# A change to a kernel

A Trainium2 kernel in Tile for eight cores. Each change is traced through the code before it is run; then its result is given, and at the end why.

## The inputs

From the reference program:

~~~python
kernel_name = 'mk_sandwich_d1_jaxref_r4_604cac'
~~~

The reference program's inputs, by name, type and shape, before any split over the cores:

~~~text
L0_attn_x: bfloat16 [8, 512, 256]
L0_attn_log_A_real: bfloat16 [256, 64]
L0_attn_A_imag: bfloat16 [256, 64]
L0_attn_C_re: bfloat16 [256, 64]
L0_attn_C_im: bfloat16 [256, 64]
L0_attn_log_dt: bfloat16 [256]
L0_attn_D: bfloat16 [256]
L0_attn_ln_w: bfloat16 [256]
L0_attn_ln_b: bfloat16 [256]
L0_ffn_ln_g: bfloat16 [256]
L0_ffn_ln_b: bfloat16 [256]
L0_ffn_rW: bfloat16 [256, 8]
L0_ffn_rb: bfloat16 [8]
L0_ffn_W1: bfloat16 [8, 256, 512]
L0_ffn_b1: bfloat16 [8, 512]
L0_ffn_W2: bfloat16 [8, 512, 256]
L0_ffn_b2: bfloat16 [8, 256]
~~~

## The kernel

This version passes the check below.

~~~python
import contextlib
import numpy as np
import ml_dtypes
from concourse import bass, mybir
F32 = mybir.dt.float32
BF16 = mybir.dt.bfloat16
ALU = mybir.AluOpType
ACT = mybir.ActivationFunctionType
GROUPS = [list(range(8))]
CORES = ("core_a", "core_b", "hbm")
EPS = 1e-5
TWO_PI = 2.0 * np.pi
MAGIC = float(1.5 * 2**23)
def input_shard_spec():
    h = (CORES, None)
    return {
        "L0_attn_x": (CORES, None, None),
        "L0_attn_log_A_real": h,
        "L0_attn_A_imag": h,
        "L0_attn_C_re": h,
        "L0_attn_C_im": h,
        "L0_attn_log_dt": (CORES,),
        "L0_attn_D": (CORES,),
    }
def _bf(a):
    return np.ascontiguousarray(a).astype(ml_dtypes.bfloat16)
def _fwd(pos):
    f = np.arange(128)[None, :].astype(np.float64)
    re = np.cos(TWO_PI * f * pos / 256)
    im = -np.sin(TWO_PI * f * pos / 256)
    im[:, 0] = np.cos(np.pi * pos[:, 0])
    return np.concatenate([re, im], axis=1)
def _c0():
    c = np.zeros((128, 84))
    c[:32, 0:32] = np.eye(32)
    c[:, 32:48] = 32.0 * np.arange(16)
    c[:, 48] = 1.0
    c[:, 49:81] = np.arange(32)
    return _bf(c)
def _cdft():
    m = np.arange(128)[:, None].astype(np.float64)
    f = m
    mt = m.T
    g1 = 2 * np.cos(TWO_PI * f * mt / 256) / 256
    g1[0] = 1.0 / 256
    g2 = -g1
    g2[0] = np.cos(np.pi * mt[0]) / 256
    g3 = -2 * np.sin(TWO_PI * f * mt / 256) / 256
    g3[0] = 0
    return _bf(np.concatenate([_fwd(m), g1, g2, g3, np.eye(128)], axis=1))
def _cph():
    b = np.arange(32)[:, None].astype(np.float64)
    c = np.zeros((64, 4, 256))
    for o in range(4):
        c[:32, o] = _fwd(128.0 + 32 * o + b)
        c[32:, o] = _fwd(32.0 * o + b)
    return _bf(c.reshape(64, 1024))
def kernel(tc, ins, outs):
    nc = tc.nc
    V, S, G, T = nc.vector, nc.scalar, nc.gpsimd, nc.tensor
    I = {k.replace("L0_attn_", "a_").replace("L0_ffn_", "f_"): v for k, v in ins.items()}
    out = outs[0]
    c0_d = nc.inline_tensor(_c0(), name="c0t")
    cd_d = nc.inline_tensor(_cdft(), name="cdft")
    cp_d = nc.inline_tensor(_cph(), name="cph")
    with (
        tc.sbuf_pool(name="sb", bufs=1) as sb,
        tc.sbuf_pool(name="wk", bufs=2) as wk,
        tc.psum_pool(name="psA", bufs=3) as psA,
        tc.psum_pool(name="psB", bufs=2) as psB,
        tc.psum_pool(name="psC", bufs=2) as psC,
        tc.psum_pool(name="psY", bufs=1) as psY,
    ):
        def pa(shape, dt=F32, name="pa"):
            return psA.tile(shape, dt, name=name, tag="A")
        def pb(shape, dt=F32, name="pb"):
            return psB.tile(shape, dt, name=name, tag="B")
        def py(shape, dt=F32, name="py"):
            return psY.tile(shape, dt, name=name, tag="Y")
        def pc(shape, dt=F32, name="pc"):
            return psC.tile(shape, dt, name=name, tag="C")
        def st(shape, dt=F32, name="t"):
            return sb.tile(shape, dt, name=name, tag=name)
        prm = [st([32, 64], BF16, f"prm{i}") for i in range(4)]
        c0 = st([128, 84], BF16, "c0")
        ldt = st([128, 16], BF16, "ldt")
        x = st([128, 4, 256], BF16, "x")
        dd = st([64, 32], BF16, "dd")
        cd = st([128, 768], BF16, "cd")
        cp = st([64, 4, 256], BF16, "cp")
        nc.gpsimd.dma_start(
            out=ldt[:], in_=I["a_log_dt"][:].rearrange("(g d) -> g d", g=2).unsqueeze(1).to_broadcast([2, 64, 16])
        )
        nc.sync.dma_start(out=prm[0][:], in_=I["a_log_A_real"][:, :])
        nc.scalar.dma_start(out=c0[:], in_=c0_d[:, :])
        nc.sync.dma_start(out=prm[1][:], in_=I["a_A_imag"][:, :])
        nc.sync.dma_start(out=prm[2][:], in_=I["a_C_re"][:, :])
        nc.sync.dma_start(out=prm[3][:], in_=I["a_C_im"][:, :])
        nc.gpsimd.dma_start(out=x[:], in_=I["a_x"][0].rearrange("(c p) h -> p c h", p=128))
        nc.sync.dma_start(out=cd[:], in_=cd_d[:, :])
        nc.sync.dma_start(out=cp[:], in_=cp_d[:, :].rearrange("p (o f) -> p o f", o=4))
        nc.sync.dma_start(out=dd[32:33, :], in_=I["a_D"][:].unsqueeze(0))
        lnw = st([128, 256], BF16, "lnw")
        lnb = st([128, 256], BF16, "lnb")
        nc.sync.dma_start(out=lnw[:], in_=I["a_ln_w"][:].partition_broadcast(128))
        nc.sync.dma_start(out=lnb[:], in_=I["a_ln_b"][:].partition_broadcast(128))
        bt = st([36, 128], BF16, "bt")
        nc.sync.dma_start(out=bt[0:32, :], in_=I["f_b1"][:, :].rearrange("e (j p) -> (e j) p", p=128))
        nc.sync.dma_start(out=bt[32:34, :], in_=I["f_ln_g"][:].rearrange("(k p) -> k p", p=128))
        nc.sync.dma_start(out=bt[34:36, :], in_=I["f_ln_b"][:].rearrange("(k p) -> k p", p=128))
        b2 = st([8, 256], BF16, "b2")
        nc.sync.dma_start(out=b2[:], in_=I["f_b2"][:, :])
        rw = st([128, 2, 8], BF16, "rw")
        nc.sync.dma_start(out=rw[:], in_=I["f_rW"][:, :].rearrange("(k p) e -> p k e", p=128))
        rb = st([128, 8], BF16, "rb")
        nc.sync.dma_start(out=rb[:], in_=I["f_rb"][:].partition_broadcast(128))
        w = st([128, 8, 2048], BF16, "w")
        w1 = w[:, :, 0:1024].rearrange("p e (k f) -> p e k f", k=2)
        w2 = w[:, :, 1024:2048].rearrange("p e (j h) -> p e j h", j=4)
        first = 5
        def weights(lo, hi):
            for e in range(lo, hi):
                nc.sync.dma_start(out=w1[:, e], in_=I["f_W1"][e].rearrange("(k p) f -> p k f", p=128))
                nc.sync.dma_start(out=w2[:, e], in_=I["f_W2"][e].rearrange("(j p) h -> p j h", p=128))
        weights(0, first)
        id32 = c0[0:32, 0:32]
        fa = cd[:, 0:256]
        g1, g2, g3, ident = (cd[:, 256 + 128 * i : 384 + 128 * i] for i in range(4))
        halfpi = st([128, 1], name="halfpi")
        V.memset(halfpi[:], TWO_PI / 4)
        mhalf = st([128, 4], name="mhalf")
        V.memset(mhalf[:], -0.5)
        dum = st([128, 4], name="dum")
        order = contextlib.ExitStack()
        ET = mybir.EngineType
        order.enter_context(tc.manual_schedule(engines={ET.DVE, ET.Activation, ET.Pool}))
        S.activation(dum[:, 0:1], halfpi[:], ACT.Exp)
        def stats(src, name, n):
            mv = st([128, n, 2], name=name + "mv")
            for i in range(n):
                s6 = wk.tile([128, 6], F32, name=name + "s6", tag="s6", bufs=8)
                V.bn_stats(s6[:], src(i))
                V.bn_aggr(mv[:, i, :], s6[:])
            return mv
        last_pow = [None]
        def rsq(mv, name, n, scale=1.0, eps=EPS):
            r = st([128, n], name=name + "r")
            ve = st([128, n], name=name + "ve")
            V.tensor_scalar(ve[:], mv[:, :, 1], scale, eps, ALU.mult, ALU.add)
            last_pow[0] = G.tensor_tensor(r[:], ve[:], mhalf[:, 0:n], ALU.pow)
            return r
        pT = pc([128, 4, 16], name="pT")
        pT2 = pc([128, 4, 16], name="pT2")
        for i in range(4):
            for g in range(2):
                T.matmul(
                    (pT if i < 2 else pT2)[64 * g : 64 * g + 64, i, :],
                    lhsT=prm[i][:],
                    rhs=id32[:, 16 * g : 16 * g + 16],
                    start=True,
                    stop=True,
                )
        dt = st([128, 16], name="dt")
        S.activation(dt[:], ldt[:], ACT.Exp)
        ea = st([128, 16], name="ea")
        S.activation(ea[:], pT[:, 0, :], ACT.Exp)
        u = st([128, 16], name="u")
        V.scalar_tensor_tensor(u[:], pT[:, 1, :], 1.0 / TWO_PI, dt[:], ALU.mult, ALU.mult)
        dre = st([128, 16], name="dre")
        V.scalar_tensor_tensor(dre[:], ea[:], -1.0, dt[:], ALU.mult, ALU.mult)
        idx = c0[:, 32:81].unsqueeze(1).to_broadcast([128, 16, 49])
        t = st([128, 16, 49], name="tph")
        V.tensor_tensor(t[:], u[:].unsqueeze(2).to_broadcast([128, 16, 49]), idx, ALU.mult)
        ra = st([128, 16, 49], name="ra")
        G.tensor_tensor(ra[:], dre[:].unsqueeze(2).to_broadcast([128, 16, 49]), idx, ALU.mult)
        c4 = st([128, 3, 16], name="c4")
        V.tensor_copy(c4[:, 0, :], pT[:, 1, :])
        V.tensor_copy(c4[:, 1:3, :], pT2[:, 2:4, :])
        aimc, cr, ci = (c4[:, i, :] for i in range(3))
        E = st([128, 16, 49], name="E")
        S.activation(E[:], ra[:], ACT.Exp)
        S.activation(dum[:, 1:2], E[:, 0, 0:1], ACT.Sin)
        rr = st([128, 16, 49], name="rr")
        V.tensor_scalar(rr[:], t[:], MAGIC, None, ALU.add)
        f = st([128, 16, 49], name="f")
        V.scalar_tensor_tensor(f[:], rr[:], MAGIC, t[:], ALU.subtract, ALU.subtract)
        af = st([128, 16, 49], name="af")
        V.scalar_tensor_tensor(af[:], f[:], -1.0, f[:], ALU.mult, ALU.max)
        cs = st([128, 2, 16, 49], name="cs")
        S.activation(cs[:, 1], f[:], ACT.Sin, scale=-TWO_PI * (1 - 1e-6))
        S.activation(cs[:, 0], af[:], ACT.Sin, bias=halfpi[:], scale=-TWO_PI * (1 - 1e-6))
        S.activation(dum[:, 2:3], cs[:, 0, 0, 0:1], ACT.Gelu)
        a2 = st([128, 2, 16], name="a2")
        G.tensor_tensor(a2[:, 0, :], ea[:], ea[:], ALU.mult)
        G.tensor_tensor(a2[:, 1, :], aimc, aimc, ALU.mult)
        q = st([128, 4, 16], name="q")
        G.tensor_tensor(q[:, 0, :], ci, aimc, ALU.mult)
        G.tensor_tensor(q[:, 1, :], cr, ea[:], ALU.mult)
        G.tensor_tensor(q[:, 2, :], ci, ea[:], ALU.mult)
        G.tensor_tensor(q[:, 3, :], cr, aimc, ALU.mult)
        den = st([128, 16], name="den")
        G.tensor_tensor(den[:], a2[:, 0, :], a2[:, 1, :], ALU.add)
        qq = st([128, 2, 16], name="qq")
        G.tensor_tensor(qq[:, 0, :], q[:, 0, :], q[:, 1, :], ALU.subtract)
        G.tensor_tensor(qq[:, 1, :], q[:, 2, :], q[:, 3, :], ALU.add)
        inv = st([128, 16], name="inv")
        V.reciprocal(inv[:], den[:])
        qr = st([128, 16], name="qr")
        V.scalar_tensor_tensor(qr[:], qq[:, 0, :], 2.0, inv[:], ALU.mult, ALU.mult)
        qi = st([128, 16], name="qi")
        V.scalar_tensor_tensor(qi[:], qq[:, 1, :], -2.0, inv[:], ALU.mult, ALU.mult)
        mv1 = st([128, 4, 2], name="mv1")
        def xstats(cs_):
            for c in cs_:
                s6 = wk.tile([128, 6], F32, name="s6", tag="s6", bufs=8)
                V.bn_stats(s6[:], x[:, c, :])
                V.bn_aggr(mv1[:, c, :], s6[:])
        xstats((0,))
        ecs = st([128, 2, 16, 17], name="ecs")
        R = st([128, 2, 16, 2, 32], BF16, "R")
        for c, eng in ((1, V), (0, G)):
            V.tensor_tensor(ecs[:, c], cs[:, c, :, 0:17], E[:, :, 0:17], ALU.mult)
            eng.tensor_tensor(R[:, c, :, 0], cs[:, c, :, 17:49], E[:, :, 17:49], ALU.mult)
            S.copy(R[:, c, :, 1], R[:, c, :, 0])
        nr = ecs[:, 0, :, 16:17].rearrange("p h o -> p (h o)")
        ni = ecs[:, 1, :, 16:17].rearrange("p h o -> p (h o)")
        al = st([128, 4, 16], name="al")
        V.tensor_tensor(al[:, 1, :], ni, qi[:], ALU.mult)
        V.tensor_tensor(al[:, 3, :], ni, qr[:], ALU.mult)
        V.scalar_tensor_tensor(al[:, 0, :], nr, 1.0, qr[:], ALU.subtract, ALU.mult)
        V.scalar_tensor_tensor(al[:, 2, :], nr, 1.0, qi[:], ALU.subtract, ALU.mult)
        ab = st([128, 2, 16], name="ab")
        V.tensor_tensor(ab[:, 0, :], al[:, 0, :], al[:, 1, :], ALU.subtract)
        V.tensor_tensor(ab[:, 1, :], al[:, 2, :], al[:, 3, :], ALU.add)
        m1 = st([128, 2, 16, 16], name="m1")
        m2 = st([128, 2, 16, 16], name="m2")
        for i, m in enumerate((m1, m2)):
            V.tensor_tensor(
                m[:], ecs[:, :, :, 0:16], ab[:, i, :].unsqueeze(1).unsqueeze(3).to_broadcast([128, 2, 16, 16]), ALU.mult
            )
        L = st([128, 2, 16, 16], BF16, "L")
        V.tensor_tensor(L[:, 0], m1[:, 0], m2[:, 1], ALU.subtract)
        V.scalar_tensor_tensor(L[:, 1], m1[:, 1], -1.0, m2[:, 0], ALU.mult, ALU.subtract)
        xstats((1, 2, 3))
        r1 = rsq(mv1, "n1", 4)
        x1 = st([128, 4, 256], BF16, "x1")
        def xnorm(cs_):
            for c in cs_:
                V.tensor_scalar(x1[:, c, :], x[:, c, :], mv1[:, c, 0:1], r1[:, c : c + 1], ALU.subtract, ALU.mult)
        dd1 = st([64, 32], BF16, "dd1")
        G.tensor_scalar(dd1[32:33, :], dd[32:33, :], 1.0, None, ALU.add)
        kb = st([64, 16, 32], BF16, "kb")
        G.memset(kb[0:32, 0:4, :], 0.0)
        for g in range(2):
            pk = pc([64, 16, 16], name="pk")
            rows = slice(64 * g, 64 * g + 64)
            for h in range(16):
                for c in range(2):
                    T.matmul(
                        pk[:, h, :],
                        lhsT=R[rows, c, h].rearrange("p g b -> p (g b)"),
                        rhs=L[rows, c, h, :],
                        start=(c == 0),
                        stop=(c == 1),
                    )
            hs = slice(16 * g, 16 * g + 16)
            V.tensor_copy(kb[0:32, 4:16, hs], pk[0:32, :, 0:12].rearrange("p h a -> p a h"))
            S.copy(kb[32:64, :, hs], pk[32:64].rearrange("p h a -> p a h"))
        pf = [pc([128, 128], name=f"pf{c}") for c in range(2)]
        for c in range(2):
            for o in range(4):
                T.matmul(
                    pf[c][:],
                    lhsT=cp[:, o, c * 128 : c * 128 + 128],
                    rhs=kb[:, o : o + 13 : 4, :],
                    start=(o == 0),
                    stop=False,
                    skip_group_check=True,
                )
            T.matmul(
                pf[c][:, 0:32],
                lhsT=cp[32:33, 0, c * 128 : c * 128 + 128],
                rhs=dd1[32:33, :],
                start=False,
                stop=True,
                skip_group_check=True,
            )
        xf = st([128, 3, 4, 256], BF16, "xf")
        def spectrum(half):
            hs = slice(2 * half, 2 * half + 2)
            for c in range(2):
                p = pc([128, 2, 256], name="pxf")
                T.matmul(p[:], lhsT=fa[:, c * 128 : c * 128 + 128], rhs=x1[:, hs, :], start=True, stop=True)
                S.copy(xf[:, c, hs, :], p[:])
            G.tensor_copy(xf[:, 2, hs, :], xf[:, 0, hs, :])
        ks = st([128, 2, 128], BF16, "ks")
        V.tensor_copy(ks[:, 0], pf[0][:])
        S.copy(ks[:, 1], pf[1][:])
        xnorm(range(4))
        kall = st([128, 8, 256], BF16, "kall")
        with tc.collective(replica_groups=GROUPS, shared_outs=[kall[:]], sems=1) as cc:
            (recv,) = cc.sems
            inc = cc.remote_dma_broadcast_einops(
                kall[:], ks[:].rearrange("p c n -> p (c n)"), remote_sem=recv, repeat="R p f -> S p R f"
            )
            cc.wait_inc(recv, inc, acquire=[kall[:]])
        spectrum(0)
        spectrum(1)
        S.copy(w[0:1, first:8, 0:2048:1024], kall[0:1, 0 : 8 - first, 0:2])
        weights(first, 8)
        pbt = pa([128, 36], name="pbt")
        T.matmul(pbt[:], lhsT=bt[:], rhs=ident[0:36, 0:36], start=True, stop=True)
        cols = st([128, 36], name="cols")
        S.copy(cols[:], pbt[:])
        kv = kall[:].rearrange("p r (c d h) -> p c d r h", c=2, d=4)
        x2 = st([128, 4, 256], F32, "x2")
        acc = st([128, 4, 256], F32, "acc")
        inverse = ((g1, g2), (g3, g3))
        def conv(c0_, n):
            y = py([128, n, 256], name="y")
            last = c0_ + n - 1
            steps = []
            def products(d, w, c, pr, lo, k):
                (G if d >= 2 else V).tensor_tensor(
                    pr[:, c].rearrange("p n (r h) -> p n r h", r=8),
                    xf[:, w + c, lo : lo + k, :].rearrange("p n (r h) -> p n r h", r=8),
                    kv[:, c, d].unsqueeze(1).to_broadcast([128, k, 8, 32]),
                    ALU.mult,
                )
            def pair(d, w, pr, lo):
                (G if d >= 2 else V).tensor_tensor(
                    pr[:, :, 0].rearrange("p c (r h) -> p c r h", r=8),
                    xf[:, w : w + 2, lo, :].rearrange("p c (r h) -> p c r h", r=8),
                    kv[:, :, d],
                    ALU.mult,
                )
            def invert(d, w, c, pr, k):
                T.matmul(
                    y[:, n - k : n, :],
                    lhsT=inverse[w][c],
                    rhs=pr[:, c],
                    start=(d == 0 and w == 0 and c == 0),
                    stop=(d == last and w == 1 and c == 1),
                    skip_group_check=True,
                )
            def step(d, w, c, box):
                lo = max(c0_ - d, 0)
                k = last - d - lo + 1
                if c == 0:
                    box.append(wk.tile([128, 2, k, 256], BF16, name="pr", tag=f"pr{k}{d >= 2}", bufs=6))
                pr = box[0]
                if k == 1:
                    if c == 0:
                        pair(d, w, pr, lo)
                        invert(d, w, 0, pr, k)
                        invert(d, w, 1, pr, k)
                else:
                    products(d, w, c, pr, lo, k)
                    invert(d, w, c, pr, k)
            for d in range(last + 1):
                k = last - d - max(c0_ - d, 0) + 1
                for w in range(2):
                    box = []
                    for c in range(2 if k > 1 else 1):
                        steps.append(lambda d=d, w=w, c=c, box=box: step(d, w, c, box))
            return y, steps
        pending = []
        marks = {}
        def fill(k):
            for _ in range(min(k, len(pending))):
                pending.pop(0)()
        def chain(c0_, n, y, nm):
            mv2 = stats(lambda i: y[:, i, :], nm + "n2", n)
            r2 = rsq(mv2, nm + "n2", n)
            tt = st([128, n, 256], F32, nm + "tt")
            for i in range(n):
                V.scalar_tensor_tensor(tt[:, i, :], y[:, i, :], mv2[:, i, 0:1], lnw[:], ALU.subtract, ALU.mult)
            for i in range(n):
                V.scalar_tensor_tensor(tt[:, i, :], tt[:, i, :], r2[:, i : i + 1], lnb[:], ALU.mult, ALU.add)
            mv3 = stats(lambda i: tt[:, i, :], nm + "n3", n)
            r3 = rsq(mv3, nm + "n3", n)
            fill(2)
            xs = st([128, n, 256], F32, nm + "xs")
            for i in range(n):
                V.scalar_tensor_tensor(xs[:, i, :], tt[:, i, :], r3[:, i : i + 1], x[:, c0_ + i, :], ALU.mult, ALU.add)
            mv4 = stats(lambda i: xs[:, i, :], nm + "n4", n)
            r4b = rsq(mv4, nm + "n4b", n, 1.0 + EPS, EPS * EPS)
            marks[nm + "pow"] = last_pow[0]
            fill(2)
            z0 = st([128, n, 256], BF16, nm + "z0")
            for i in range(n):
                marks[nm] = V.tensor_scalar(
                    z0[:, i, :], xs[:, i, :], mv4[:, i, 0:1], r4b[:, i : i + 1], ALU.subtract, ALU.mult
                )
            zT = st([128, 2, n * 128], BF16, nm + "zT")
            for k in range(2):
                pz = pc([128, n * 128], BF16, name="pz")
                for i in range(n):
                    T.transpose(pz[:, i * 128 : i * 128 + 128], z0[:, i, k * 128 : k * 128 + 128], ident)
                S.activation(zT[:, k, :], pz[:], ACT.Identity, bias=cols[:, 34 + k : 35 + k], scale=cols[:, 32 + k : 33 + k])
            r4 = rsq(mv4, nm + "n4", n)
            fill(3)
            c3 = st([128, n], name=nm + "c3")
            G.tensor_tensor(c3[:], mv3[:, :, 0], r3[:], ALU.mult)
            for i in range(n):
                G.tensor_scalar(
                    acc[:, c0_ + i, :], xs[:, i, :], mv4[:, i, 0:1], r4[:, i : i + 1], ALU.subtract, ALU.mult
                )
                G.tensor_scalar(x2[:, c0_ + i, :], xs[:, i, :], c3[:, i : i + 1], None, ALU.subtract)
            return zT
        def router(c0_, n, zT, nm):
            pl = pc([128, n, 8], name="pl")
            for i in range(n):
                for k in range(2):
                    T.matmul(pl[:, i, :], lhsT=zT[:, k, i * 128 : i * 128 + 128], rhs=rw[:, k, :], start=(k == 0), stop=(k == 1))
            sp = [128, n, 8]
            lg = st(sp, name=nm + "lg")
            V.tensor_tensor(lg[:], pl[:], rb[:].unsqueeze(1).to_broadcast(sp), ALU.add)
            mx = st(sp, name=nm + "mx")
            for i in range(n):
                V.max(mx[:, i, :], lg[:, i, :])
            sh = st(sp, name=nm + "sh")
            V.tensor_tensor(sh[:], lg[:], mx[:, :, 0:1].to_broadcast(sp), ALU.subtract)
            th = st(sp, name=nm + "th")
            S.activation(th[:], sh[:], ACT.Tanh, scale=0.5)
            om = st(sp, name=nm + "om")
            V.tensor_scalar(om[:], th[:], -1.0, 1.0, ALU.mult, ALU.add)
            V.reciprocal(om[:], om[:])
            ex = st(sp, name=nm + "ex")
            em = st(sp, name=nm + "em")
            Z = st([128, n], name=nm + "Z")
            s2 = st([128, n], name=nm + "s2")
            for i in range(n):
                V.scalar_tensor_tensor(ex[:, i], th[:, i], 1.0, om[:, i], ALU.add, ALU.mult, accum_out=Z[:, i : i + 1])
            for i in range(n):
                V.scalar_tensor_tensor(
                    em[:, i], lg[:, i], mx[:, i, 1:2], ex[:, i], ALU.is_ge, ALU.mult, accum_out=s2[:, i : i + 1]
                )
            dn = st([128, n], name=nm + "dn")
            V.scalar_tensor_tensor(dn[:], Z[:], 1e-8, s2[:], ALU.mult, ALU.max)
            V.reciprocal(dn[:], dn[:])
            wt = st(sp, name=nm + "wt")
            V.tensor_tensor(wt[:], em[:], dn[:].unsqueeze(2).to_broadcast(sp), ALU.mult)
            return wt
        def bias2(c0_, n, wt, nm):
            wtb = st([128, n, 8], BF16, nm + "wtb")
            V.tensor_copy(wtb[:], wt[:])
            pw = pc([8, n * 128], BF16, name="pw")
            for i in range(n):
                T.transpose(pw[:, i * 128 : i * 128 + 128], wtb[:, i, :], ident)
            wT = st([8, n * 128], BF16, nm + "wT")
            V.tensor_copy(wT[:], pw[:])
            pq = pc([128, n, 256], name="pq")
            for i in range(n):
                T.matmul(pq[:, i, :], lhsT=wT[:, i * 128 : i * 128 + 128], rhs=b2[:], start=True, stop=True)
            hs = slice(c0_, c0_ + n)
            V.tensor_tensor(acc[:, hs, :], acc[:, hs, :], pq[:], ALU.add)
        def hidden(n, e, zT):
            hid = wk.tile([128, 4, n * 128], BF16, name="hid", tag=f"hid{n}", bufs=8)
            for j in range(4):
                ph = pa([128, 256], name="ph")[:, 0 : n * 128]
                for k in range(2):
                    T.matmul(ph, lhsT=w1[:, e, k, j * 128 : j * 128 + 128], rhs=zT[:, k, :], start=(k == 0), stop=(k == 1))
                S.activation(hid[:, j, :], ph, ACT.Gelu, bias=cols[:, e * 4 + j : e * 4 + j + 1])
            return hid
        def project(c0_, i, e, hid, wt):
            po = pb([128, 256], name="po")
            for j in range(4):
                T.matmul(po[:], lhsT=hid[:, j, i * 128 : i * 128 + 128], rhs=w2[:, e, j, :], start=(j == 0), stop=(j == 3))
            a = acc[:, c0_ + i, :]
            V.scalar_tensor_tensor(a, po[:], wt[:, i, e : e + 1], a, ALU.mult, ALU.add)
        ov = out[:, :, :].rearrange("b (c p) h -> p b c h", p=128)
        def finish(c):
            nm = f"c{c}"
            a = acc[:, c, :]
            mv5 = stats(lambda i: a, nm + "n5", 1)
            r5 = rsq(mv5, nm + "n5", 1)
            fin = st([128, 256], BF16, nm + "fin")
            V.tensor_scalar(a, a, mv5[:, 0, 0:1], None, ALU.subtract)
            V.scalar_tensor_tensor(fin[:], a, r5[:], x2[:, c, :], ALU.mult, ALU.add)
            every = st([128, 8, 256], BF16, nm + "every")
            with tc.collective(replica_groups=GROUPS, shared_outs=[every[:]], sems=1) as cc:
                (recv,) = cc.sems
                inc = cc.remote_dma_broadcast_einops(every[:], fin[:], remote_sem=recv, repeat="R p f -> S p R f")
                cc.wait_inc(recv, inc, acquire=[every[:]])
            for b in (0, 4):
                nc.sync.dma_start(out=ov[:, b : b + 4, c], in_=every[:, b : b + 4])
        y, steps = conv(0, 1)
        for f_ in steps:
            f_()
        y1, pending = conv(1, 1)
        z0_ = chain(0, 1, y, "p0")
        fill(99)
        order.close()
        wt0 = router(0, 1, z0_, "p0")
        z1_ = chain(1, 1, y1, "p1")
        with tc.issue_after(marks["p0"].ins), tc.issue_after(marks["p0pow"].ins):
            y2, pending = conv(2, 2)
            fill(99)
        wt1 = router(1, 1, z1_, "p1")
        for e in range(8):
            project(0, 0, e, hidden(1, e, z0_), wt0)
            if e == 2:
                z2_ = chain(2, 2, y2, "p2")
            if e == 5:
                bias2(0, 1, wt0, "p0")
        finish(0)
        for e in range(8):
            project(1, 0, e, hidden(1, e, z1_), wt1)
            if e == 1:
                wt2 = router(2, 2, z2_, "p2")
            if e == 5:
                bias2(1, 1, wt1, "p1")
        finish(1)
        order.enter_context(tc.manual_schedule(engines={ET.Pool}))
        hids = []
        for e in range(8):
            hids.append(hidden(2, e, z2_))
            project(2, 0, e, hids[e], wt2)
            if e == 4:
                bias2(2, 2, wt2, "p2")
        finish(2)
        for e in range(8):
            project(2, 1, e, hids[e], wt2)
        finish(3)
        order.close()
~~~

## The check

Each version is built for the chip and then run in the instruction-level simulator with its race detector on. The run must end, and the outputs must be finite and agree with the reference within bounds. A version can fail by a data race, a semaphore race, a deadlock, NaN or inf, wrong values, a read of memory that it has not written, or a refusal by the build. The simulator fills memory that was never written with NaN and refuses most reads of bytes that still belong to an earlier tile. Tile gives a tile its slot at its first write; tiles of one tag take their slots in the order in which the code first writes them, while other ready work may be reordered; a deadlock over slots is found when the kernel is built.

## Change 1, to the kernel above

~~~diff
--- before.py
+++ after.py
@@ -317,9 +317,13 @@
         acc = st([128, 4, 256], F32, "acc")
         inverse = ((g1, g2), (g3, g3))
         def conv(c0_, n):
-            y = py([128, n, 256], name="y")
+            ybox = []
+            def yt():
+                if not ybox:
+                    ybox.append(py([128, n, 256], name="y"))
+                return ybox[0]
             last = c0_ + n - 1
-            steps = []
+            steps, psteps = [], []
             def products(d, w, c, pr, lo, k):
                 (G if d >= 2 else V).tensor_tensor(
                     pr[:, c].rearrange("p n (r h) -> p n r h", r=8),
@@ -336,7 +340,7 @@
                 )
             def invert(d, w, c, pr, k):
                 T.matmul(
-                    y[:, n - k : n, :],
+                    yt()[:, n - k : n, :],
                     lhsT=inverse[w][c],
                     rhs=pr[:, c],
                     start=(d == 0 and w == 0 and c == 0),
@@ -344,6 +348,7 @@
                     skip_group_check=True,
                 )
             def step(d, w, c, box):
+                put = deferred.append if d >= 2 else lambda f: f()
                 lo = max(c0_ - d, 0)
                 k = last - d - lo + 1
                 if c == 0:
@@ -352,26 +357,32 @@
                 if k == 1:
                     if c == 0:
                         pair(d, w, pr, lo)
-                        invert(d, w, 0, pr, k)
-                        invert(d, w, 1, pr, k)
+                        for c_ in range(2):
+                            put(lambda c_=c_: invert(d, w, c_, pr, k))
                 else:
                     products(d, w, c, pr, lo, k)
-                    invert(d, w, c, pr, k)
+                    put(lambda: invert(d, w, c, pr, k))
             for d in range(last + 1):
                 k = last - d - max(c0_ - d, 0) + 1
                 for w in range(2):
                     box = []
                     for c in range(2 if k > 1 else 1):
-                        steps.append(lambda d=d, w=w, c=c, box=box: step(d, w, c, box))
-            return y, steps
+                        (psteps if d >= 2 else steps).append(lambda d=d, w=w, c=c, box=box: step(d, w, c, box))
+            return yt, steps, psteps
         pending = []
-        marks = {}
+        marks, later = {}, {}
+        ppending, deferred = [], []
+        def pfill(k):
+            for _ in range(min(k, len(ppending))):
+                ppending.pop(0)()
         def fill(k):
             for _ in range(min(k, len(pending))):
                 pending.pop(0)()
-        def chain(c0_, n, y, nm):
+        def chain(c0_, n, yt, nm):
+            y = yt()
             mv2 = stats(lambda i: y[:, i, :], nm + "n2", n)
             r2 = rsq(mv2, nm + "n2", n)
+            pfill(1)
             tt = st([128, n, 256], F32, nm + "tt")
             for i in range(n):
                 V.scalar_tensor_tensor(tt[:, i, :], y[:, i, :], mv2[:, i, 0:1], lnw[:], ALU.subtract, ALU.mult)
@@ -379,6 +390,7 @@
                 V.scalar_tensor_tensor(tt[:, i, :], tt[:, i, :], r2[:, i : i + 1], lnb[:], ALU.mult, ALU.add)
             mv3 = stats(lambda i: tt[:, i, :], nm + "n3", n)
             r3 = rsq(mv3, nm + "n3", n)
+            pfill(1)
             fill(2)
             xs = st([128, n, 256], F32, nm + "xs")
             for i in range(n):
@@ -400,13 +412,16 @@
                 S.activation(zT[:, k, :], pz[:], ACT.Identity, bias=cols[:, 34 + k : 35 + k], scale=cols[:, 32 + k : 33 + k])
             r4 = rsq(mv4, nm + "n4", n)
             fill(3)
-            c3 = st([128, n], name=nm + "c3")
-            G.tensor_tensor(c3[:], mv3[:, :, 0], r3[:], ALU.mult)
             for i in range(n):
                 G.tensor_scalar(
                     acc[:, c0_ + i, :], xs[:, i, :], mv4[:, i, 0:1], r4[:, i : i + 1], ALU.subtract, ALU.mult
                 )
-                G.tensor_scalar(x2[:, c0_ + i, :], xs[:, i, :], c3[:, i : i + 1], None, ALU.subtract)
+            def residual():
+                c3 = st([128, n], name=nm + "c3")
+                G.tensor_tensor(c3[:], mv3[:, :, 0], r3[:], ALU.mult)
+                for i in range(n):
+                    G.tensor_scalar(x2[:, c0_ + i, :], xs[:, i, :], c3[:, i : i + 1], None, ALU.subtract)
+            later[nm] = residual
             return zT
         def router(c0_, n, zT, nm):
             pl = pc([128, n, 8], name="pl")
@@ -443,6 +458,7 @@
             V.tensor_tensor(wt[:], em[:], dn[:].unsqueeze(2).to_broadcast(sp), ALU.mult)
             return wt
         def bias2(c0_, n, wt, nm):
+            later[nm]()
             wtb = st([128, n, 8], BF16, nm + "wtb")
             V.tensor_copy(wtb[:], wt[:])
             pw = pc([8, n * 128], BF16, name="pw")
@@ -485,18 +501,23 @@
                 cc.wait_inc(recv, inc, acquire=[every[:]])
             for b in (0, 4):
                 nc.sync.dma_start(out=ov[:, b : b + 4, c], in_=every[:, b : b + 4])
-        y, steps = conv(0, 1)
+        y, steps, _ = conv(0, 1)
         for f_ in steps:
             f_()
-        y1, pending = conv(1, 1)
+        y1, pending, _ = conv(1, 1)
         z0_ = chain(0, 1, y, "p0")
         fill(99)
+        wt0 = router(0, 1, z0_, "p0")
         order.close()
-        wt0 = router(0, 1, z0_, "p0")
+        order.enter_context(tc.manual_schedule(engines={ET.Pool}))
+        y2, steps, ppending = conv(2, 2)
         z1_ = chain(1, 1, y1, "p1")
-        with tc.issue_after(marks["p0"].ins), tc.issue_after(marks["p0pow"].ins):
-            y2, pending = conv(2, 2)
-            fill(99)
+        with tc.issue_after(marks["p0"].ins):
+            for f_ in steps:
+                f_()
+        pfill(99)
+        for f_ in deferred:
+            f_()
         wt1 = router(1, 1, z1_, "p1")
         for e in range(8):
             project(0, 0, e, hidden(1, e, z0_), wt0)
@@ -512,7 +533,6 @@
             if e == 5:
                 bias2(1, 1, wt1, "p1")
         finish(1)
-        order.enter_context(tc.manual_schedule(engines={ET.Pool}))
         hids = []
         for e in range(8):
             hids.append(hidden(2, e, z2_))
~~~

### Trace

1. The diff, hunk by hunk.
 - `conv`: the `py` tile (tag "Y", bufs=1) is created lazily by `yt()`. `psteps` is split out of `steps`.
 - `invert`: its output becomes `yt()[:, n - k : n, :]`.
 - `step`: `put` runs an invert at once for d < 2 and appends it to `deferred` for d >= 2. Both the k == 1 and the else branch use it.
 - The return becomes `yt, steps, psteps`. `later`, `ppending`, `deferred` and `pfill` are new.
 - `chain`: takes `yt`, calls `y = yt()`, and gains two `pfill(1)`. `c3` and `x2` move into `residual`, stored as `later[nm]`.
 - `bias2`: calls `later[nm]()` first.
 - Tail: router p0 moves inside the first manual order. A Pool-only manual order opens before conv(2,2), and the old entry before `hids` goes. The `p0pow` edge goes. The y2 inverts for d >= 2 run after `pfill(99)`.

2. Lazy `y`. For conv(0,1), last = 0, d = 0, k = 1, so there are two steps. Each does a pair and two inverts, and `put` is the immediate lambda. The first invert calls `yt()`, which allocates and writes y. `chain` then gets the same tile from `ybox[0]`. For conv(1,1), last = 1: d = 0 gives lo = 1, k = 1, and d = 1 gives lo = 0, k = 1. That makes four steps and no psteps. Is `yt()` in `chain(1,...)` reached before any write? `fill(99)` precedes it, so all eight matmuls are already traced.

3. One "Y" slot for three tiles. Could y1's first write come ahead of y's last reader in code? In chain p0 the reads of y are the n2 `bn_stats` and the first `tt` loop. The first `fill(2)` comes after r3, past both. The two `pfill(1)` calls in chain p0 find `ppending` empty, because conv(2,2) has not been called. For y2, `conv(2, 2)` only builds lambdas and no `py` happens. In chain p1 `pfill(1)` runs psteps, which write pr tiles and append inverts without touching y2. The first `yt()` for y2 is in the `steps` loop after chain p1, past both y1 readers. The slot wait points backward in code order.

4. Contents of y2. last = 3. d=0: lo=2, k=2. d=1: lo=1, k=2. d=2: lo=0, k=2. d=3: lo=0, k=1. `steps` holds d = 0, 1 with two w and two c, so 8 steps. `psteps` holds 4 for d=2 and 2 for d=3, 6 in all. Chain p1 takes two (d=2, w=0, c=0 and c=1) and `pfill(99)` takes four. `deferred` ends with 4 + 4 = 8 inverts.

5. Do the deferred lambdas bind the wrong d, w, c or pr? They close over the locals of one `step` call, and each call has its own frame. The k == 1 loop binds `c_=c_` explicitly. The box is shared by c = 0 and c = 1 of one w, so `pr` is the right tile.

6. Accumulation flags. start is true only at d=0, w=0, c=0, the first entry of `steps`, over `y[:, 0:2, :]`. That is 512 fp32, one 2 KiB bank. stop is true at d=3, w=1, c=1, the last deferred entry. The Trainium skill's page on PSUM says a matmul with `first_mm` clears the written bits of the whole bank. Here it is the first write to y2, with all 15 others behind it on the same tile. Every deferred invert adds to columns whose bits are set, and d=3 writes only `y[:, 1:2]`. The sum is the same set of products as before.

7. pr tiles. Tag "pr2True" gets two tiles (d=2, w = 0 and 1) and "pr1True" two (d=3), each with bufs=6. Delaying the matmul readers keeps at most two slots busy per tag, so no first write waits. The shapes match the inverse lhsT and N of 512 or 256.

8. `residual` moved. Who writes `x2` before `finish` reads it? For p0, bias2 at e == 5 of the first loop precedes `finish(0)`. For p1, e == 5 of the second loop precedes `finish(1)`. For p2, e == 4 precedes `finish(2)` and `finish(3)`, and it covers i = 0 and 1. `later["p2"]` is set by chain p2 at e == 2 of the first loop. The reads are `xs`, `mv3` and `r3`, all in `sb` under names prefixed p0, p1 or p2, so no later tile takes their slots. `c3` operands are SBUF, legal for GpSimd.

9. Pool order. From chain p1 on, Pool runs in code order: two psteps among the p1 pows, the p1 acc scaling, four psteps, chain p2's pows and acc, residual p0, `finish(0)` with its pow and any Pool part of the collective, residual p1, `finish(1)`, and so on. Can a Pool instruction wait on something behind it? Chain p2's pows need y2. y2 needs the deferred matmuls, which need the psteps, and those precede chain p2. `finish(0)` needs project and bias2 p0, all earlier. `finish(1)` follows `finish(0)` with the same order on every core, so the collective wait of one meets sends that do not depend on later Pool work. Every dependency, slot release and issue edge points to an earlier line, so the earliest unissued instruction can always go.

10. Router p0 under DVE, ACT and Pool order: its inputs `z0_`, `rw`, `rb` are earlier, and pl uses tag "C" at the same place in the sequence as before. `issue_after(marks["p0"].ins)` points to the z0 `tensor_scalar` on DVE, already traced. Dropping `p0pow` removes an ordering hint on Pool. The data edges (kall, xf to pr) remain, tracked by Tile. `order.close()` followed by `enter_context` on the same ExitStack leaves one Pool order open until the final close.

11. Same-engine hazards. A pstep on Pool reads xf slot 2, copied by `G.tensor_copy`. The Trainium skill's GPSIMD page warns that Pool instructions are no barrier between cores. Both sides work on the same partitions, and Tile places semaphores for tracked dependencies.

12. Weighing. No step left a fault. The riskiest new access is the delayed inverts into y2 in the single "Y" bank. It is closed by `for f_ in steps` running before `for f_ in deferred`, both after chain p1. Next is the longer Pool order across four collectives, closed by code order itself being a feasible schedule. The forecast is a pass.

Verdict before the run: it passes the check (chance of passing: 86 in 100).

### Result

The version passed the check.

## Why change 1 passed

A near version read memory that it had not written, or went out of bounds:

~~~text
concourse.bass_interp.WorkerFailure: Worker process crashed during simulation: 1 (exit code 1), 2 (exit code 1), 3 (exit code 1), 4 (exit code 1), 5 (exit code 1), 6 (exit code 1), 7 (exit code 1), 8 (exit code 1)
Worker 1 raised RuntimeError: Attempt to read data for psum tensor y_487 (id: 17) accessed memory that's potentially conflicting with
- y_399 (line 79, id: 13)
(The other workers' errors are in this exception's `raised`, and on stderr.)
~~~

From that version to this one:

~~~diff
--- before.py
+++ after.py
@@ -318,5 +318,9 @@
         inverse = ((g1, g2), (g3, g3))
         def conv(c0_, n):
-            y = py([128, n, 256], name="y")
+            ybox = []
+            def yt():
+                if not ybox:
+                    ybox.append(py([128, n, 256], name="y"))
+                return ybox[0]
             last = c0_ + n - 1
             steps, psteps = [], []
@@ -337,5 +341,5 @@
             def invert(d, w, c, pr, k):
                 T.matmul(
-                    y[:, n - k : n, :],
+                    yt()[:, n - k : n, :],
                     lhsT=inverse[w][c],
                     rhs=pr[:, c],
@@ -345,4 +349,5 @@
                 )
             def step(d, w, c, box):
+                put = deferred.append if d >= 2 else lambda f: f()
                 lo = max(c0_ - d, 0)
                 k = last - d - lo + 1
@@ -353,9 +358,9 @@
                     if c == 0:
                         pair(d, w, pr, lo)
-                        invert(d, w, 0, pr, k)
-                        invert(d, w, 1, pr, k)
+                        for c_ in range(2):
+                            put(lambda c_=c_: invert(d, w, c_, pr, k))
                 else:
                     products(d, w, c, pr, lo, k)
-                    invert(d, w, c, pr, k)
+                    put(lambda: invert(d, w, c, pr, k))
             for d in range(last + 1):
                 k = last - d - max(c0_ - d, 0) + 1
@@ -364,8 +369,8 @@
                     for c in range(2 if k > 1 else 1):
                         (psteps if d >= 2 else steps).append(lambda d=d, w=w, c=c, box=box: step(d, w, c, box))
-            return y, steps, psteps
+            return yt, steps, psteps
         pending = []
         marks, later = {}, {}
-        ppending = []
+        ppending, deferred = [], []
         def pfill(k):
             for _ in range(min(k, len(ppending))):
@@ -374,5 +379,6 @@
             for _ in range(min(k, len(pending))):
                 pending.pop(0)()
-        def chain(c0_, n, y, nm):
+        def chain(c0_, n, yt, nm):
+            y = yt()
             mv2 = stats(lambda i: y[:, i, :], nm + "n2", n)
             r2 = rsq(mv2, nm + "n2", n)
@@ -511,4 +517,6 @@
                 f_()
         pfill(99)
+        for f_ in deferred:
+            f_()
         wt1 = router(1, 1, z1_, "p1")
         for e in range(8):
~~~

The easiest place to break was y2's accumulation. In `invert`, `start` is true only for d = 0, w = 0, c = 0, and that product belongs to `steps`, which runs after chain p1. Chain p1, however, already runs two psteps (d = 2, w = 0, c = 0 and 1) through `pfill(1)`. What keeps it right is `put = deferred.append if d >= 2 else lambda f: f()` with `for f_ in deferred`: only the Pool products run early, and all 8 late inverts follow the opening matmul.

The near version called `invert` inside the pstep. The first matmul into y2 was then one with start false, which adds to what the bank holds wherever the written bits are set. Tag "Y" has one slot, last held by y1. The message, a read for `y_487` conflicting with `y_399`, fits that: the pair is y2 over y1, since y2 was the only tile of tag "Y" whose first matmul had start false.

The deciding rule is the Trainium skill's PSUM page: a group whose first matmul lacks `first_mm` accumulates where an earlier matmul left the bit set. By that page the later start would also overwrite those two early products (not run on a chip). The lazy `yt()` alone is not what closes this, as a slot is given at first write.

The trace in hindsight. The forecast was right. Step 6 decides it, with step 4's order: the start matmul is "the first entry of `steps`", and the 8 deferred inverts follow. The recount agrees: d = 0, 1, 2 and 3 give 4 inverts each, 16 in all, so "all 15 others" holds; `psteps` holds 6, two taken in chain p1 and four by `pfill(99)`. Steps 3 and 12 name the right bank and the right line. The pass settles, for this check, the slot doubt of step 3 and the Pool order doubt of step 9.

To carry over. When products of a PSUM accumulation are moved earlier, check that the matmul carrying `start` is still the first one of its group traced into that tile; moving the elementwise products alone is safe only if their matmuls stay behind it.
